# A change to a kernel

A Trainium2 kernel in Tile. Each change is traced through the code before it is run; then its result is given, and at the end why.

## The inputs

From the reference program:

~~~python
kernel_name = 'mk_macaron_d2_jaxref_r8_6e0142'
~~~

The reference program's inputs, by name, type and shape:

~~~text
L0_attn_x: float32 [8, 256, 128]
L0_attn_ln_gamma: float32 [128]
L0_attn_ln_beta: float32 [128]
L0_attn_w_qkv: float32 [128, 3072]
L0_attn_w_out: float32 [1024, 128]
L0_attn_b_out: float32 [128]
L0_ffn_ew: float32 [6, 3]
L0_ffn_act_w: float32 [6]
L0_ffn_We: float32 [20, 128, 128]
L0_ffn_be: float32 [20, 128]
L0_ffn_Wq: float32 [6, 128, 128]
L0_ffn_Wk: float32 [6, 128, 128]
L0_ffn_Wv: float32 [6, 128, 128]
L0_ffn_Wo: float32 [6, 128, 128]
L0_ffn_ln_g: float32 [128]
L0_ffn_ln_b: float32 [128]
L1_attn_in_proj_w: float32 [512, 128]
L1_attn_conv1d_w: float32 [256, 1, 4]
L1_attn_conv1d_bias: float32 [256]
L1_attn_x_proj_w: float32 [96, 256]
L1_attn_dt_proj_w: float32 [256, 64]
L1_attn_dt_proj_b: float32 [256]
L1_attn_A_log: float32 [256, 16]
L1_attn_D: float32 [256]
L1_attn_conv1db_w: float32 [256, 1, 4]
L1_attn_conv1db_bias: float32 [256]
L1_attn_x_projb_w: float32 [96, 256]
L1_attn_dt_projb_w: float32 [256, 64]
L1_attn_dt_projb_b: float32 [256]
L1_attn_A_b_log: float32 [256, 16]
L1_attn_D_b: float32 [256]
L1_attn_out_proj_w: float32 [128, 256]
L1_attn_fft_conv_w: float32 [512, 512, 5]
L1_attn_fft_conv_b: float32 [512]
L1_ffn_gate_w: float32 [128, 8]
L1_ffn_w1: float32 [8, 128, 64]
L1_ffn_w2: float32 [8, 64, 128]
L1_ffn_w3: float32 [8, 128, 64]
~~~

## The kernel

This version passes the check below. Parts that the changes do not touch are left out, as marked.

~~~python
from contextlib import ExitStack
import numpy as np
import concourse.bass as bass
import concourse.tile as tile
from concourse import mybir
from concourse._compat import with_exitstack
from concourse.masks import make_identity
F32 = mybir.dt.float32
BF16 = mybir.dt.bfloat16
AF = mybir.ActivationFunctionType
ALU = mybir.AluOpType
AX = mybir.AxisListType
PSUM = bass.MemoryType.PSUM
P = 128
B, S, D = 8, 256, 128
CT = 512
NCH = B * S // CT
NT = CT // P
NODES = 6
FH, FD = 8, 16
CELL = []
_first = 0
# ... lines 23 to 32 left out
AH, AD = 16, 64
NG = AH // 4
E, EH = 8, 64
DI, DS, DR, K = 256, 16, 64, 4
COLS = {}
# ... lines 38 to 56 left out
NCOLS = _at
def psum(ctx, tc):
    return ctx.enter_context(tc.tile_pool(name="ps", bufs=2, space=PSUM, reuse_waits="tile"))
def ln_stats(nc, pool, nhalf, src, eps):
    n = src.shape[1]
    st = pool.tile([P, n, 6], F32, tag="ln_st", name="ln_st", bufs=2)
    mv = pool.tile([P, n, 2], F32, tag="ln_mv", name="ln_mv", bufs=2)
    for i in range(n):
        nc.vector.bn_stats(st[:, i, :], src[:, i, :])
        nc.vector.bn_aggr(mv[:, i, :], st[:, i, :])
    ve = pool.tile([P, n], F32, tag="ln_ve", name="ln_ve", bufs=2)
    nc.gpsimd.tensor_scalar(ve, mv[:, :, 1], float(eps), None, ALU.add)
    rs = pool.tile([P, n], F32, tag="ln_rs", name="ln_rs", bufs=2)
    nc.gpsimd.tensor_tensor(rs, ve, nhalf[:, 0:n], ALU.pow)
    return mv, rs
def ln_apply(nc, src, dst, mv, rs):
    for i in range(src.shape[1]):
        nc.vector.tensor_scalar(
            dst[:, i, :], src[:, i, :], mv[:, i, 0:1], rs[:, i : i + 1], ALU.subtract, ALU.mult
        )
def layernorm(nc, pool, nhalf, src, dst, eps):
    ln_apply(nc, src, dst, *ln_stats(nc, pool, nhalf, src, eps))
def to_features(nc, ps, ident, src, dst, scale=None, bias=None):
    pt = ps.tile([P, CT], F32, tag="p", name="pt")
    for t in range(NT):
        nc.tensor.transpose(pt[:, t * P : (t + 1) * P], src[:, t, :], ident)
    if scale is None:
        nc.scalar.copy(dst, pt)
    else:
        nc.scalar.activation(dst, pt, AF.Identity, scale=scale, bias=bias)
def ffn_weights(nc, tc, cpool, ident, cols, ins):
    w = {}
    w["qk"] = cpool.tile([P, NODES, 2, P], F32, name="w_qk")
    w["v"] = cpool.tile([P, NODES, P], F32, name="w_v")
    w["res"] = cpool.tile([P, NODES, P], F32, name="w_res")
    w["o"] = cpool.tile([P, NODES, P], F32, name="w_o")
    w["bqk"] = cpool.tile([P, NODES, 2, 2], F32, name="b_qk")
    w["bres"] = cpool.tile([P, NODES], F32, name="b_res")
    w["bres_row"] = cpool.tile([P, P], F32, name="b_res_row")
    w["g"] = cpool.tile([P, P], F32, name="ln_g_row")
    w["b"] = cpool.tile([P, P], F32, name="ln_b_row")
    ew, act = cols[:, COLS["ew"]], cols[:, COLS["act_w"]]
    be = cols[:, COLS["be"]]
    def row(dst, col, scale):
        pr = ps.tile([P, P], F32, tag="p", name="pr")
        nc.tensor.matmul(pr, col.to_broadcast([P, P]), ident, start=True, stop=True)
        nc.vector.tensor_scalar(dst, pr, scale, None, ALU.mult)
    mask = cpool.tile([P, 2], F32, name="head_rows")
    ones = cpool.tile([P, 2], F32, name="ones_rows")
    for g in range(2):
        nc.vector.tensor_reduce(
            mask[:, g : g + 1],
            ident.rearrange("p (j s d) -> p s j d", s=2, d=FD)[:, g],
            AX.XY,
            ALU.add,
        )
        nc.vector.reduce_sum(ones[:, g : g + 1], ident[:, FD * (1 - g) :: 32], axis=AX.X)
    w["mask"] = mask
    with ExitStack() as ctx:
        ps = psum(ctx, tc)
        row(w["g"], cols[:, COLS["ln_g"]], 0.5)
        row(w["b"], cols[:, COLS["ln_b"]], 0.5)
        raw = ctx.enter_context(tc.tile_pool(name="ffn_raw", bufs=1))
        weT = raw.tile([P, NODES, 3, P], F32, name="weT")
        wqk = raw.tile([P, NODES, 2, P], F32, name="wqk_raw")
        wv = raw.tile([P, NODES, P], F32, name="wv_raw")
        wres = raw.tile([P, NODES, P], F32, name="wres_raw")
        wo = raw.tile([P, NODES, P], F32, name="wo_raw")
        nc.sync.dma_start(out=weT, in_=ins["ffn_weT"])
        nc.scalar.dma_start(out=wqk, in_=ins["ffn_wqk"])
        nc.sync.dma_start(out=wv, in_=ins["ffn_wv"])
        nc.scalar.dma_start(out=wres, in_=ins["ffn_weq"])
        nc.sync.dma_start(out=wo, in_=ins["ffn_wo"])
        for c in range(NODES):
            pb = ps.tile([P, 2], F32, tag="c", bufs=1, name="pb")
            for i in range(2):
                e = ew[:, 3 * c + i : 3 * c + i + 1]
                pw = ps.tile([P, P], F32, tag="p", name="pw")
                nc.tensor.matmul(pw, weT[:, c, i, :], wqk[:, c, i, :], start=True, stop=True)
                nc.vector.tensor_scalar(w["qk"][:, c, i, :], pw, e, None, ALU.mult)
                nc.tensor.matmul(
                    pb[:, i : i + 1],
# ... lines 139 to 143 left out
            pw = ps.tile([P, P], F32, tag="p", name="pw")
# ... lines 145 to 148 left out
            for i in range(2):
                e = ew[:, 3 * c + i : 3 * c + i + 1]
                for g in range(2):
# ... lines 152 to 155 left out
                    if i == 1:
                        nc.vector.tensor_tensor(dst, dst, ones[:, g : g + 1], ALU.add)
            nc.vector.tensor_scalar(
                w["res"][:, c, :], wres[:, c, :], ew[:, 3 * c : 3 * c + 1], None, ALU.mult
            )
            nc.vector.tensor_scalar(w["o"][:, c], wo[:, c], act[:, c : c + 1], None, ALU.mult)
            pv = ps.tile([P, 2], F32, tag="p", name="pv")
# ... lines 163 to 165 left out
            bv = raw.tile([P, 1], F32, tag="bv", name="bv", bufs=2)
# ... lines 167 to 171 left out
            )
            nc.vector.tensor_tensor(bres, bres, pv[:, 1:2], ALU.add)
        row(w["bres_row"], w["bres"][:, NODES - 1 : NODES], 1.0)
    return w
def ffn(nc, tc, ident, nhalf, x, w):
    with ExitStack() as ctx:
        ps = psum(ctx, tc)
        pool = ctx.enter_context(tc.tile_pool(name="ffn", bufs=2))
        shifts = []
        for i in range(3):
            z = pool.tile([P, 2, 2, P], F32, name=f"negmax{i}", bufs=1)
            nc.gpsimd.memset(z, 0.0)
            shifts.append(z)
        vas = []
        for i in range(4):
            v = pool.tile([P, 2, FH, 2 * FD], F32, name=f"va{i}", bufs=1)
            nc.gpsimd.memset(v[:, :, :, FD:], 1.0)
            vas.append(v)
        node = [{} for _ in range(NCH)]
        items = [(c, ch, b) for c in range(NODES) for ch in range(NCH) for b in range(2)]
        N = len(items)
        state = [{} for _ in items]
        def start(ch):
            stats = ln_stats(nc, pool, nhalf, x[ch], 1e-5)
            yield
            xn = pool.tile([P, NT, D], F32, tag="xn", name="xn")
            ln_apply(nc, x[ch], xn, *stats)
            yield
            n0 = pool.tile([P, CT], F32, name=f"node_{ch}_in", bufs=1)
            to_features(nc, ps, ident, xn, n0)
            node[ch][-1] = n0
        def pair(first, second):
            pp = ps.tile([P, 2, S], F32, tag="p", name="pp")
            reads = [f(*a, pp[:, i, :]) for i, (f, *a) in enumerate((first, second))]
            for read in reads:
                if read is not None:
                    read()
        def project(n, i, pp):
            if not 0 <= n < N:
                return
            c, ch, b = items[n]
            src = node[ch][CELL[c][1][i]][:, b * S : (b + 1) * S]
            if i < 2:
                nc.tensor.matmul(pp, w["qk"][:, c, i, :], src, start=True, stop=True)
                t = pool.tile([P, 2, S], F32, tag=f"qk{i}", name=f"qk{i}", bufs=4)
                state[n][i] = t
                def read():
                    for g in range(2):
                        nc.scalar.activation(
                            t[:, g, :],
                            pp,
                            AF.Identity,
                            scale=w["mask"][:, g : g + 1],
                            bias=w["bqk"][:, c, i, g : g + 1],
                        )
                return read
            pp = pp.rearrange("p (t h d) -> p t h d", t=2, d=FD)
            for t in range(2):
                nc.tensor.matmul(
# ... lines 231 to 236 left out
            va = vas[n % 4]
            state[n][2] = va
            return lambda: nc.scalar.copy(va[:, :, :, 0:FD], pp)
        def scores(a, b, g, ja, jb):
            todo = []
            for n, j0 in ((b, jb), (a, ja)):
                if not 0 <= n < N:
                    continue
                st = state[n]
                sc = ps.tile([P, 2, 2, S], F32, tag="s", bufs=3, name="sc")
                lhs, rhs = (st[0], st[1]) if n == a else (st[1], st["qa"])
                todo.append((n, j0, sc, lhs, rhs))
            for t in range(2):
                for _, j0, sc, lhs, rhs in todo:
                    for j in range(2):
                        r = slice(32 * (j0 + j), 32 * (j0 + j) + 32)
                        nc.tensor.matmul(
                            sc[:, j, t, :],
                            lhs[r, g, t * P : (t + 1) * P],
                            rhs[r, g, :],
                            start=True,
                            stop=True,
                        )
            for n, j0, sc, _, _ in todo:
                if n == a:
                    sh = state[n].setdefault("sh", shifts[n % 3])
                    to = sh[:, g, :, :].rearrange("p q (j d) -> p j q d", d=32)
                    nc.vector.tensor_reduce(
                        to[:, j0 : j0 + 2, :, FD * (1 - g)], sc, AX.X, ALU.max, negate=True
                    )
                else:
                    ex = pool.tile([P, 2, 2, S], F32, tag="ex", name="ex", bufs=8)
                    nc.scalar.activation(ex, sc, AF.Exp, scale=FD**-0.5)
                    for j in range(2):
                        state[n]["ex", g, j0 + j] = ex[:, j]
        def shift(n, g, pm):
            if not 0 <= n < N:
                return
            st = state[n]
            for qt in range(2):
                nc.tensor.transpose(pm[:, qt * P : (qt + 1) * P], st["sh"][:, g, qt, :], ident)
            if g == 0:
                st["qa"] = pool.tile([P, 2, S], F32, tag="qa", name="qa", bufs=3)
            return lambda: nc.vector.tensor_tensor(
                st["qa"][:, g, :], st[0][:, g, :], pm, ALU.add
            )
        def values(n):
            if not 0 <= n < N:
                return
            st = state[n]
            pc = ps.tile([P, 2, S], F32, tag="p", name="pc")
            for g in range(2):
                for kt in range(2):
                    for j in range(4):
                        nc.tensor.matmul(
                            pc[32 * j : 32 * j + 32, g, :],
                            st[2][:, kt, 2 * j + g, :],
                            st["ex", g, j][:, kt, :],
                            start=(kt == 0),
                            stop=(kt == 1),
                        )
            st["pc"] = pc
        def divide(n, part):
            if not 0 <= n < N:
                return
            st = state[n]
            if part == 0:
                st["tp"] = tp = pool.tile([P, 2, 8, 32], F32, tag="tp", name="tp")
                nc.vector.transpose(
                    tp.rearrange("p g b r -> p (g b r)"), st["pc"].rearrange("p g q -> p (g q)")
                )
                return
            tp = st["tp"]
            rec = pool.tile([P, 2, 8, 1], F32, tag="rec", name="rec")
            nc.vector.reciprocal(rec, tp[:, :, :, FD : FD + 1])
            cn = pool.tile([P, 8, 2, FD], F32, tag="cn", name="cn")
            nc.vector.tensor_tensor(
                cn.rearrange("p b g d -> p g b d"),
                tp[:, :, :, 0:FD],
                rec.to_broadcast([P, 2, 8, FD]),
                ALU.mult,
            )
            st["ctx"] = pool.tile([P, S], F32, tag="ctxT", name="ctxT")
            nc.vector.transpose(st["ctx"], cn.rearrange("p b g d -> p (b g d)"))
        def output(n, pn):
            if not 0 <= n < N:
                return
            c, ch, b = items[n]
            t0 = b * S
            nq, cx = node[ch][CELL[c][1][0]], state[n]["ctx"]
            state[n].clear()
            if c < NODES - 1:
                nc.tensor.matmul(pn, w["res"][:, c, :], nq[:, t0 : t0 + S], start=True, stop=False)
                nc.tensor.matmul(pn, w["o"][:, c, :], cx, start=False, stop=True)
                if b == 0:
                    node[ch][c] = pool.tile([P, CT], F32, name=f"node_{ch}_{c}", bufs=1)
                to = node[ch][c][:, t0 : t0 + S]
                return lambda: nc.scalar.activation(
                    to, pn, AF.Identity, bias=w["bres"][:, c : c + 1]
                )
            pn = pn.rearrange("p (t d) -> p t d", t=2)
            for t in range(2):
                ts = slice(t * P, (t + 1) * P)
                nc.tensor.matmul(
                    pn[:, t, :],
# ... lines 342 to 347 left out
            y = pool.tile([P, 2, D], F32, tag="y", name="y")
            def read():
                nc.vector.tensor_tensor(y, pn, bcast(w["bres_row"], 2), ALU.add)
                last.append((y, x[ch][:, 2 * b : 2 * b + 2, :], ln_stats(nc, pool, nhalf, y, 1e-6)))
            return read
        last = []
        def close():
            while last:
                y, xs, stats = last.pop(0)
                yn = pool.tile([P, 2, D], F32, tag="yn", name="yn")
                ln_apply(nc, y, yn, *stats)
                nc.gpsimd.tensor_tensor(yn, yn, bcast(w["g"], 2), ALU.mult)
                nc.gpsimd.tensor_tensor(xs, xs, bcast(w["b"], 2), ALU.add)
                nc.gpsimd.tensor_tensor(xs, xs, yn, ALU.add)
        starts = [start(ch) for ch in range(NCH)]
        for _ in starts[0]:
            pass
        ordered = {mybir.EngineType.PE, mybir.EngineType.DVE, mybir.EngineType.Activation}
        with tc.manual_schedule(engines=ordered):
            for i in range(-2, N + 3):
                for ch in range(1, NCH):
                    if 2 * ch - 5 <= i:
                        next(starts[ch], None)
                scores(i + 1, i, 0, 0, 2)
                pair((shift, i, 1), (project, i + 2, 0))
                scores(i + 1, i, 0, 2, 0)
                close()
                divide(i - 2, 1)
                values(i - 1)
                scores(i + 1, i, 1, 0, 2)
                divide(i - 1, 0)
                pair((project, i + 2, 1), (shift, i + 1, 0))
                scores(i + 1, i, 1, 2, 0)
                pair((project, i + 1, 2), (output, i - 2))
            close()
def bcast(row, n):
    return row.rearrange("p (o m) -> p o m", o=1).to_broadcast([P, n, row.shape[1]])
def attention(nc, tc, ident, nhalf, x, cols, w):
    with ExitStack() as ctx:
        pool = ctx.enter_context(tc.tile_pool(name="attn", bufs=2))
        ps = psum(ctx, tc)
        sel = pool.tile([P, P], F32, name="sel", bufs=1)
# ... lines 390 to 392 left out
        ones = pool.tile([P, 32], F32, name="ones", bufs=1)
        nc.gpsimd.memset(ones, 1.0)
        shifts = []
        for i in range(3):
            z = pool.tile([P, 2, P], F32, name=f"anegmax{i}", bufs=1)
            nc.gpsimd.memset(z, 0.0)
            shifts.append(z)
        pr = ps.tile([P, P], F32, tag="p", name="pr")
        nc.tensor.matmul(
            pr, cols[:, COLS["b_out"]].to_broadcast([P, P]), ident, start=True, stop=True
        )
        brow = pool.tile([P, P], F32, name="brow", bufs=1)
        nc.vector.tensor_copy(brow, pr)
        items = [(ch, g, b) for ch in range(NCH) for g in range(NG) for b in range(2)]
        N = len(items)
        state = [{} for _ in items]
        chunks = [{} for _ in range(NCH)]
        roped = {}
        def start(ch):
            xn = pool.tile([P, NT, D], F32, tag="xn", name="xn")
            xm = pool.tile([P, NT, D], F32, tag="xm", name="xm")
# ... lines 414 to 422 left out
            xT = pool.tile([P, CT], F32, tag="xT", name="xT")
            to_features(
                nc, ps, ident, xm, xT, scale=cols[:, COLS["gamma"]], bias=cols[:, COLS["beta"]]
            )
            nc.gpsimd.tensor_tensor(x[ch], x[ch], bcast(brow, NT), ALU.add)
            chunks[ch]["xT"] = xT
            chunks[ch]["va"] = pool.tile([P, NT, 2, CT], F32, tag="va", name="va")
        def project(ch, i):
            if not (0 <= ch < NCH and 0 <= i < 2 * NT):
                return
            i, t = i // NT, i % NT
            pv = ps.tile([P, CT], F32, tag="p", name="pv")
# ... lines 435 to 442 left out
        def rope(n, i, half):
            if not 0 <= 2 * n < N:
                return
            ch, g, _ = items[2 * n]
            pp = ps.tile([P, 2, S], F32, tag="p", name="pp")
            nc.tensor.matmul(
                pp, w["qk"[i]][:, g, half, :], chunks[ch]["xT"], start=True, stop=True
            )
            cs = roped.setdefault((n, i), [])
            for name in ("cos", "sin"):
                t = pool.tile([P, 2, S], F32, tag=f"rope{name}", name=f"rope{name}", bufs=3)
                nc.vector.tensor_tensor(t, pp, bcast(w[name], 2), ALU.mult)
                cs.append(t)
            if half == 0:
                return
            c0, s0, c1, s1 = cs
            t = pool.tile([P, 2, 2, S], F32, tag=f"rot{i}", name=f"rot{i}", bufs=3)
            nc.gpsimd.tensor_tensor(t[:, 0], c0, s1, ALU.subtract)
            nc.gpsimd.tensor_tensor(t[:, 1], c1, s0, ALU.add)
            roped[n, i] = t
        def scores(n, shifted):
            if not 0 <= n < N:
                return
            st = state[n]
            q, k = (roped[n // 2, i][:, :, items[n][2], :] for i in range(2))
            lhs, rhs = (k, q) if shifted else (q, k)
            sc = [ps.tile([P, 2, 2, S], F32, tag="s", bufs=3, name="sc") for _ in range(2)]
            for t in range(2):
                for part in range(3 if shifted else 2):
                    for j in range(4):
                        r = slice(32 * j, 32 * j + 32)
                        nc.tensor.matmul(
                            sc[j // 2][:, j % 2, t, :],
                            lhs[r, part, t * P : (t + 1) * P] if part < 2 else sel[r, :],
                            rhs[r, part, :] if part < 2 else st["nm"][r, :],
                            start=(part == 0),
                            stop=(part == (2 if shifted else 1)),
                        )
            for i in range(2):
                if shifted:
                    ex = pool.tile([P, 2, 2, S], F32, tag="ex", name="ex", bufs=4)
                    nc.scalar.activation(ex, sc[i], AF.Exp, scale=AD**-0.5)
                    for j in range(2):
                        st["ex", 2 * i + j] = ex[:, j]
                else:
                    sh = st.setdefault("sh", shifts[n % 3])
                    to = sh.rearrange("p q (j d) -> p j q d", d=32)
                    nc.vector.tensor_reduce(
                        to[:, 2 * i : 2 * i + 2, :, 0], sc[i], AX.X, ALU.max, negate=True
                    )
        def shift(n):
            if not 0 <= n < N:
                return
            pm = ps.tile([P, S], F32, tag="p", name="pm")
            for qt in range(2):
                nc.tensor.transpose(pm[:, qt * P : (qt + 1) * P], state[n]["sh"][:, qt, :], ident)
            nm = pool.tile([P, S], F32, tag="nm", name="nm")
            nc.scalar.copy(nm, pm)
            state[n]["nm"] = nm
        def values(n):
            if not 0 <= n < N:
                return
            st = state[n]
            ch, g, b = items[n]
            va = chunks[ch]["va"]
            pc = ps.tile([P, 2, S], F32, tag="p", name="pc")
            pl = ps.tile([P, S], F32, tag="p", name="pl")
            for part, dst in ((0, pc[:, 0, :]), (1, pc[:, 1, :]), (2, pl)):
                for kt in range(2):
                    for j in range(4):
                        at = (4 * g + j) * AD % CT + 32 * part
                        v = va[:, 2 * b + kt, g // 2, at : at + 32] if part < 2 else ones
                        nc.tensor.matmul(
                            dst[32 * j : 32 * j + 32, :],
                            v,
                            st["ex", j][:, kt, :],
                            start=(kt == 0),
                            stop=(kt == 1),
                        )
            st["tp"] = tp = pool.tile([P, 2, 8, 32], F32, tag="tp", name="tp")
            nc.vector.transpose(
                tp.rearrange("p a b r -> p (a b r)"), pc.rearrange("p a q -> p (a q)")
            )
            st["tl"] = tl = pool.tile([P, 8, 32], F32, tag="tl", name="tl")
            nc.vector.transpose(tl.rearrange("p b r -> p (b r)"), pl)
        def divide(n, part):
            if not 0 <= n < N:
                return
            st = state[n]
            tp = st["tp"]
            if part == 0:
                rec = pool.tile([P, 8, 1], F32, tag="rec", name="rec")
                nc.vector.reciprocal(rec, st["tl"][:, :, 0:1])
                for half in range(2):
                    nc.vector.tensor_tensor(
                        tp[:, half], tp[:, half], rec.to_broadcast([P, 8, 32]), ALU.mult
                    )
                return
            ch, g, b = items[n]
            if b == 0 and g == 0:
                chunks[ch]["ct"] = [
                    pool.tile([P, NG, 2, S], F32, tag=f"ct{i}", name=f"ct{i}") for i in range(2)
                ]
            ct = chunks[ch]["ct"][b]
            nc.vector.transpose(
                ct[:, g].rearrange("p a q -> p (a q)"), tp.rearrange("p a b r -> p (a b r)")
            )
            st.clear()
        def output(n):
# ... lines 552 to 555 left out
            po = ps.tile([P, 2, D], F32, tag="p", name="po")
# ... lines 557 to 567 left out
        per = 2 * NG
        starts = [start(ch) for ch in range(NCH)]
        for _ in starts[0]:
# ... lines 571 to 587 left out
NF = 7 + 132
def experts_and_mixer(nc, tc, ident, nhalf, x, cols, ins, w, store):
# ... lines 590 to 593 left out
    UNITS, LOW = 32, DR + 2 * DS
    with ExitStack() as ctx:
        pool = ctx.enter_context(tc.tile_pool(name="mamba", bufs=1))
        ps = psum(ctx, tc)
        A = pool.tile([P, 2, 2, 4, 4], F32, name="A")
# ... lines 599 to 601 left out
        xT = pool.tile([P, 2, S + 6], F32, name="xT")
# ... lines 603 to 609 left out
        before, after = {}, {}
        def at(slot, f, *a, last=False):
            (after if last else before).setdefault(slot, []).append(lambda: f(*a))
        def bank(shape):
            return ps.tile(shape, F32, tag="p", bufs=1, name="p")
# ... lines 615 to 629 left out
        def transform():
# ... lines 631 to 640 left out
            fold["fw"] = fw = pool.tile([P, 2, 6, D], F32, tag="t3", name="fw")
# ... lines 642 to 644 left out
        def fetch(tap):
            if tap is None:
                fold["FA"] = pool.tile([P, 2, 2 * S], F32, tag="mag", name="s_FA")
                nc.sync.dma_start(out=fold["FA"], in_=ins["s_FA"])
                fold["in_x"] = pool.tile([P, 2, D], F32, tag="mix0", name="s_in_x")
                nc.sync.dma_start(out=fold["in_x"], in_=ins["s_in_x"])
                return
            fold[tap] = pool.tile([P, 4, 2 * DI], F32, tag="f8", name="s_fft", bufs=2)
            nc.sync.dma_start(out=fold[tap], in_=ins["s_fft"][:, tap])
        def conv_weights(tap, i):
# ... lines 655 to 665 left out
            elif tap < 2:
                fold["first", i] = pool.tile([P, 2 * DI], F32, tag="sq", name="first", bufs=2)
# ... lines 668 to 672 left out
        def standard(src, dst, stats):
            rs, shift = stats
            for i in range(src.shape[1]):
                nc.scalar.activation(
                    dst[:, i, :],
                    src[:, i, :],
                    AF.Identity,
                    scale=rs[:, i : i + 1],
                    bias=shift[:, i : i + 1],
                )
        def statistics(src):
            mv, rs = ln_stats(nc, pool, nhalf, src, 1e-5)
            shift = pool.tile([P, src.shape[1]], F32, tag="ln_shift", name="ln_shift", bufs=2)
            nc.gpsimd.tensor_tensor(shift, mv[:, :, 0], rs, ALU.mult)
            nc.gpsimd.tensor_scalar(shift, shift, -1.0, None, ALU.mult)
            return rs, shift
        class Experts:
            def __init__(self, store=None):
                self.store = store
                self.chunks = [{} for _ in range(NCH)]
                self.tiles = [{} for _ in range(NCH * NT)]
            def early(self, n):
# ... lines 695 to 700 left out
                elif i == 1:
                    both = pool.tile([P, 2, CT], F32, tag="dA", name="xn_xT", bufs=4)
# ... lines 703 to 707 left out
            def late(self, n):
# ... lines 709 to 717 left out
                elif i == 2:
# ... lines 719 to 727 left out
                    nmax = pool.tile([P, NT, 1], F32, tag="nmax", name="nmax")
                    nc.vector.tensor_reduce(nmax, pg, AX.X, ALU.max)
                    got["eg"] = eg = pool.tile([P, NT, E], F32, tag="eg", name="eg")
                    nc.vector.tensor_tensor(eg, pg, nmax.to_broadcast([P, NT, E]), ALU.subtract)
                    nc.scalar.activation(eg, eg, AF.Exp)
            def gates(self, got):
                eg = got["eg"]
                den = pool.tile([P, NT, 1], F32, tag="den", name="den")
                nc.vector.tensor_reduce(den, eg, AX.X, ALU.add)
                nc.vector.reciprocal(den, den)
                sc = pool.tile([P, NT, 2 * E], F32, tag="sc", name="sc")
                nc.gpsimd.memset(sc[:, :, E:], -1.0)
                nc.vector.tensor_tensor(sc[:, :, 0:E], eg, den.to_broadcast([P, NT, E]), ALU.mult)
                best = pool.tile([P, NT, 8], F32, tag="best", name="best")
# ... lines 742 to 744 left out
                mark = pool.tile([P, NT, 2 * E], F32, tag="mark", name="mark")
                for t in range(NT):
                    nc.vector.match_replace(mark[:, t, :], best[:, t, :], sc[:, t, :], -2.0)
                got["gate"] = gate = pool.tile([P, NT, E, 1], F32, tag="gate", name="gate", bufs=2)
# ... lines 749 to 751 left out
            def hidden(self, n):
# ... lines 753 to 755 left out
                ph = ps.tile([P, 2, E, EH], F32, tag="u", name="ph")
# ... lines 757 to 760 left out
                h = pool.tile([P, 2, E, EH], F32, tag="h", name="hid", bufs=2)
                gate = got["gate"][:, t : t + 1, :, :].to_broadcast([P, 2, E, EH])
                nc.vector.tensor_tensor(h, ph, gate, ALU.mult)
                both = pool.tile([P, 2, 4, P], F32, tag="hc", name="sg_hT", bufs=4)
# ... lines 765 to 767 left out
                self.tiles[n]["both"] = both
            def turn(self, n, pa):
                if not 0 <= n < NCH * NT:
                    return
                both = self.tiles[n]["both"]
                for k in range(4):
                    nc.tensor.transpose(pa[:, 0, k * P : (k + 1) * P], both[:, 0, k, :], ident)
                nc.scalar.copy(both[:, 1].rearrange("p k l -> p (k l)"), pa[:, 0, :])
            def close(self, n, pa):
                if not 0 <= n < NCH * NT:
                    return
                c, t = n // NT, n % NT
                hT = self.tiles[n]["both"][:, 1]
                for k in range(4):
                    nc.tensor.matmul(
                        pa[:, 1, 0:D], hT[:, k, :], w["w2"][:, k, :], start=(k == 0), stop=(k == 3)
                    )
                xt = x[c][:, t, :]
                nc.vector.scalar_tensor_tensor(xt, pa[:, 1, 0:D], 0.5, xt, ALU.mult, ALU.add)
                self.tiles[n].clear()
                if t == NT - 1 and self.store is not None:
                    self.store(c)
            def step(self, n):
                self.early(n)
                self.hidden(n)
                if 0 <= n - 1 < NCH * NT or 0 <= n - 2 < NCH * NT:
                    pa = ps.tile([P, 2, CT], F32, tag="a", bufs=1, name="pa")
                    self.close(n - 2, pa)
                    self.turn(n - 1, pa)
                self.late(n)
        def normalize(ch, part):
            got = gots[ch]
            h = part % 2
            xh = x[ch][:, 2 * h : 2 * h + 2, :]
            if part < 2:
                got["stats", h] = statistics(xh)
                return
            if h == 0:
                got["xn"] = pool.tile([P, NT, D], F32, tag="xn", name="xn")
            standard(xh, got["xn"][:, 2 * h : 2 * h + 2, :], got["stats", h])
        def features(ch):
            pt = bank([P, 2, S])
            for t in range(NT):
                nc.tensor.transpose(
                    pt[:, t // 2, t % 2 * P : (t % 2 + 1) * P], gots[ch]["xn"][:, t, :], ident
                )
            nc.scalar.copy(xTm, pt)
        def gate(ch, t):
            got = gots[ch]
            if t == 0:
                got["sz"] = pool.tile([P, 2, CT], F32, tag="sz", name="sz", bufs=3)
            pz = bank([P, 2, S])
            nc.tensor.matmul(
                pz, w["inT"][:, DI + t * P : DI + (t + 1) * P], xTm, start=True, stop=True
            )
            nc.scalar.copy(got["sz"][:, t, :], pz.rearrange("p b l -> p (b l)"))
        def convolve(ch, t, r):
            got = gots[ch]
            if r == 0:
                got["u", t] = pool.tile([P, 2, CT], F32, tag=f"u{t}", name=f"u{t}", bufs=1 + t)
# ... lines 828 to 839 left out
        def exponentials():
            nc.scalar.preload_act_table_set("natural_log_exp_and_others")
        def silu(*tiles):
            for f in tiles:
                v, bias = f()
                if bias is None:
                    nc.scalar.activation(v, v, AF.Silu)
                else:
                    nc.scalar.activation(v, v, AF.Silu, bias=bias)
            exponentials()
        def ranks(ch, r):
            got = gots[ch]
            if r == 0:
                got["low"] = pool.tile([LOW, 2, CT], F32, tag="low", name="low")
            px = bank([P, CT])[0:LOW, :]
            for t in range(2):
                nc.tensor.matmul(
                    px, w["xproj"][:, r, t, :], got["u", t][:, r, :], start=(t == 0), stop=(t == 1)
                )
            nc.scalar.copy(got["low"][:, r, :], px)
        def rows(ch, r, k):
            got = gots[ch]
            name = "BC"[k]
            got[name, r] = to = pool.tile([P, CT], F32, tag=f"{name}{r}", name=f"{name}{r}")
            n = DR + DS * k
            for d in range(P // DS):
                nc.sync.dma_start(out=to[DS * d : DS * (d + 1)], in_=got["low"][n : n + DS, r, :])
        def steps(ch, t, r):
            got = gots[ch]
            if r == 0:
                got["dl", t] = pool.tile([P, 2, CT], F32, tag=f"dl{t}", name=f"dl{t}")
                got["ab"] = pool.tile([P, 2, CT], F32, tag="ab", name="ab")
# ... lines 872 to 882 left out
        def softplus(ch):
            ab = gots[ch]["ab"]
            nc.scalar.activation(ab, ab, AF.Exp, scale=-1.0)
            nc.scalar.activation(ab, ab, AF.Ln, bias=1.0)
        def delta(ch, t, part):
# ... lines 888 to 893 left out
            du = pool.tile([P, 2, CT], F32, tag=f"du{t}", name=f"du{t}")
# ... lines 895 to 900 left out
        def unit(n):
            s = n % UNITS
            return n // UNITS, s // 16, s // 8 % 2, s // 2 % 4, s % 2
        units = [{} for _ in range(NCH * UNITS)]
        N = len(units)
        def spread(n, m):
            todo = []
            if 0 <= n < N:
                ch, t, r, i, jp = unit(n)
                pU = ps.tile([P, 2, CT], F32, tag="u", name="pU")
                todo.append((pU, gots[ch]["du", t][:, r, :], i, 2 * (1 - jp)))
                units[n]["dB"] = pU
            if 0 <= m < N:
                ch, t, r, i, jp = unit(m)
                pA = ps.tile([P, 2, CT], F32, tag="a", bufs=1, name="pA")
# ... lines 916 to 922 left out
            if 0 <= m < N:
                ch, t, r, i, jp = unit(m)
                dA = pool.tile([P, 2, CT], F32, tag="dA", name="dA", bufs=4)
# ... lines 926 to 931 left out
        def feed(n):
            if not 0 <= n < N:
                return
            ch, t, r, i, jp = unit(n)
            dB = units[n]["dB"]
            nc.vector.tensor_tensor(dB, dB, bcast(gots[ch]["B", r], 2), ALU.mult)
        def scan(n):
            if not 0 <= n < N:
                return
            ch, t, r, i, jp = unit(n)
            st = units[n]
            h = pool.tile([P, 2, CT], F32, tag="h", name="h", bufs=2)
            hf, af, bf = (v.rearrange("p t l -> p (t l)") for v in (h, st["dA"], st["dB"]))
            if r == 1:
                hf, af, bf = (v[:, ::-1] for v in (hf, af, bf))
            nc.vector.tensor_tensor_scan(hf, af, bf, 0.0, ALU.mult, ALU.add)
            st["hc"] = hc = pool.tile([P, 2, CT], F32, tag="hc", name="hc", bufs=4)
            nc.gpsimd.tensor_tensor(hc, h, bcast(gots[ch]["C", r], 2), ALU.mult)
        def skip(ch, t, r):
            got = gots[ch]
            if r == 0:
                got["y", t] = ps.tile([P, CT], F32, tag="y", bufs=1, name="py")
            nc.tensor.matmul(
                got["y", t], w["D"][:, 2 * r + t, :], got["u", t][:, r, :], start=(r == 0), stop=False
            )
# ... lines 957 to 970 left out
        def frequencies(ch, b):
            got = gots[ch]
            if b == 0:
                got["xe"] = pool.tile([P, 2, 2, NF], F32, tag="xe", name="xe")
            pf = bank([P, 2, NF])
            for lt in range(2):
                nc.tensor.matmul(
                    pf, got["xn"][:, 2 * b + lt, :], w["FT"][:, lt, :], start=(lt == 0), stop=(lt == 1)
                )
            nc.scalar.copy(got["xe"][:, :, b, :], pf)
        def pairs(ch, o):
            got = gots[ch]
            M = NF - 4
            if o == 1:
                got["sd"] = pool.tile([P, 2, 2, 2, 2, M], F32, tag="f8", name="sd", bufs=2)
            lo, hi = (got["xe"][:, :, :, v : v + M] for v in (2 - o, 2 + o))
            for k, op in enumerate((ALU.add, ALU.subtract)):
                nc.gpsimd.tensor_tensor(got["sd"][:, k, o - 1], hi, lo, op)
        def mix(ch, co, odd):
            got = gots[ch]
            M = NF - 4
# ... lines 992 to 1001 left out
            got["mix", odd] = m = pool.tile([P, 2, M], F32, tag=f"mix{odd}", name=f"mix{odd}")
            nc.scalar.copy(m, pm)
        def mirror(ch, co):
            got = gots[ch]
            if co == 0:
                got["sc"] = pool.tile([P, 4, 2, S], F32, tag="f8", name="fsc", bufs=2)
            sc = got["sc"][:, co]
            e, o = got["mix", 0], got["mix", 1]
            nc.gpsimd.tensor_tensor(sc[:, :, 0:3], e[:, :, 0:3], o[:, :, 0:3], ALU.add)
            nc.gpsimd.tensor_tensor(sc[:, :, 3:129], e[:, :, 9:135], o[:, :, 9:135], ALU.add)
            nc.gpsimd.tensor_tensor(
                sc[:, :, 255:128:-1], e[:, :, 7:134], o[:, :, 7:134], ALU.subtract
            )
        def halves(ch, k):
            got = gots[ch]
            if k == 0:
                got["sp"] = pool.tile([P, 2, 2, 2, S], F32, tag="f8", name="sp", bufs=2)
            v = got["sc"].rearrange("p (c t) b l -> p t c b l", t=2)
            nc.gpsimd.tensor_tensor(
                got["sp"][:, k], v[:, 0], v[:, 1], (ALU.add, ALU.subtract)[k]
            )
        def product(dst, re, im, e):
            nc.tensor.matmul(dst, re, w["G"][:, e, 0, :], start=True, stop=False)
            nc.tensor.matmul(dst, im, w["G"][:, e, 1, :], start=False, stop=True)
        def over_channels(ch, b, kt):
            got = gots[ch]
            if b == kt == 0:
                got["t3"] = pool.tile([P, 2, 4, 2 * S], F32, tag="t3", name="t3")
            p3 = bank([P, 2, S])
            ks = slice(kt * P, (kt + 1) * P)
            for e in range(2):
                product(p3[:, e, :], got["sp"][:, e, 0, b, ks], got["sp"][:, e, 1, b, ks], e)
            nc.scalar.copy(got["t3"][:, b, kt, :], p3.rearrange("p e c -> p (e c)"))
        def folds(ch, b, k):
            t3 = gots[ch]["t3"][:, b]
            nc.gpsimd.tensor_tensor(
                t3[:, 2 + k, :], t3[:, 0, :], t3[:, 1, :], (ALU.add, ALU.subtract)[k]
            )
        def over_tokens(ch, b, e):
            got = gots[ch]
            if b == e == 0:
                got["mag"] = pool.tile([P, 2, 2, S], F32, tag="mag", name="mag")
# ... lines 1044 to 1047 left out
            sq = pool.tile([P, 2, 2, P], F32, tag="sq", name="sq", bufs=2)
# ... lines 1049 to 1055 left out
        def magnitude(ch):
            nc.scalar.activation(gots[ch]["mag"], gots[ch]["mag"], AF.Sqrt)
            exponentials()
        def largest(ch):
            got = gots[ch]
            got["z"] = z = pool.tile([P, 4], F32, tag="zmax", name="zmax", bufs=2)
            nc.vector.tensor_reduce(
                z, got["sz"].rearrange("p t (b l) -> p (t b) l", b=2), AX.X, ALU.max
            )
            got["za"] = za = pool.tile([P, 4], F32, tag="za", name="za", bufs=2)
            nc.vector.scalar_tensor_tensor(za, z, -1.0, z, ALU.mult, ALU.max)
        def moments(ch, t):
            got = gots[ch]
            if t == 0:
                got["mv"] = pool.tile([P, 4, 2], F32, tag="f_mv", name="f_mv")
            st = pool.tile([P, 2, 6], F32, tag="f_st", name="f_st", bufs=2)
# ... lines 1072 to 1078 left out
            z2 = pool.tile([P, 4], F32, tag="z2", name="z2")
            nc.gpsimd.tensor_tensor(z2, z, z, ALU.mult)
            ve = pool.tile([P, 4], F32, tag="f_ve", name="f_ve")
            nc.gpsimd.tensor_tensor(ve, z2, mv[:, :, 1], ALU.mult)
            nc.gpsimd.tensor_scalar(ve, ve, 1e-5, None, ALU.add)
            got["rs"] = rs = pool.tile([P, 4], F32, tag="f_rs", name="f_rs")
            nc.gpsimd.tensor_tensor(rs, ve, nhalf[:, 0:4], ALU.pow)
            nc.gpsimd.tensor_tensor(rs, rs, got["za"], ALU.mult)
            got["shift"] = shift = pool.tile([P, 4], F32, tag="f_shift", name="f_shift")
            nc.gpsimd.tensor_tensor(shift, mv[:, :, 0], rs, ALU.mult)
            nc.gpsimd.tensor_scalar(shift, shift, -1.0, None, ALU.mult)
        def whiten(ch, t):
            got = gots[ch]
            for b in range(2):
                i = 2 * t + b
                m = got["mag"][:, t, b, :]
                nc.scalar.activation(
                    m,
                    m,
                    AF.Identity,
                    scale=got["rs"][:, i : i + 1],
                    bias=got["shift"][:, i : i + 1],
                )
        def weigh(ch, t):
            sz = gots[ch]["sz"][:, t, :]
            nc.vector.tensor_tensor(sz, gots[ch]["y", t], sz, ALU.mult)
        def join(ch):
            got = gots[ch]
            nc.gpsimd.tensor_tensor(
                got["sz"], got["sz"], got["mag"].rearrange("p t b l -> p t (b l)"), ALU.add
            )
        def output(ch):
# ... lines 1111 to 1121 left out
            o = pool.tile([P, NT, D], F32, tag="sq", name="o", bufs=2)
            nc.scalar.copy(o, po)
            nc.gpsimd.tensor_tensor(x[ch], x[ch], o, ALU.add)
        def u_of(ch, t):
            return lambda: (gots[ch]["u", t], None)
        def sz_of(ch):
            return lambda: (gots[ch]["sz"], None)
        def sc_of(ch, co):
            return lambda: (gots[ch]["sc"][:, co], fft_b[:, co : co + 1])
# ... lines 1131 to 1145 left out
        for ch in range(NCH):
# ... lines 1147 to 1236 left out
SHAPES = {
# ... lines 1238 to 1267 left out
def tile_kernel(ctx: ExitStack, tc: tile.TileContext, ins, out):
    nc = tc.nc
    cpool = ctx.enter_context(tc.tile_pool(name="const", bufs=1))
    def load(pool, names, prefix):
        got = {}
        for i, name in enumerate(names):
            src = ins[prefix + name]
            got[name] = pool.tile(list(src.shape), F32, name=prefix + name)
            (nc.sync, nc.scalar)[i % 2].dma_start(out=got[name], in_=src)
        return got
    x = []
    for ch in range(NCH):
        t = cpool.tile([P, NT, D], F32, name=f"x{ch}")
        nc.sync.dma_start(out=t, in_=ins["x"][:, ch * NT : (ch + 1) * NT, :])
        x.append(t)
    cols = cpool.tile([P, NCOLS], F32, name="cols")
    nc.scalar.dma_start(out=cols, in_=ins["cols"])
    ident = cpool.tile([P, P], F32, name="ident")
    make_identity(nc, ident)
    nhalf = cpool.tile([P, NT], F32, name="nhalf")
    nc.gpsimd.memset(nhalf, -0.5)
    w_moe = load(cpool, ("gate", "w1", "w3", "w2"), "m_")
    def store(ch):
        nc.sync.dma_start(out=out[:, ch * NT : (ch + 1) * NT, :], in_=x[ch])
    with tc.tile_pool(name="w_ffn", bufs=1) as fp:
        w_ffn = ffn_weights(nc, tc, fp, ident, cols, ins)
        with tc.tile_pool(name="w_attn", bufs=1) as wp:
# ... lines 1295 to 1298 left out
    with tc.tile_pool(name="w_mixer", bufs=1) as wp:
        w = load(wp, ("inT", "xproj", "dtT", "outT", "FT", "G", "sel", "ysel"), "s_")
        w["conv"] = wp.tile([P, 2, 5, 2 * DI], F32, name="w_conv")
        w["inK"] = wp.tile([P, 2, 2, K, P], F32, name="w_inK")
        w["D"] = wp.tile([P, 4, P], F32, name="w_D")
# ... lines 1304 to 1306 left out
    def tiles(a):
        return np.moveaxis(a.reshape(-1, P, *a.shape[1:]), 0, 1)
# ... lines 1309 to 1322 left out
    for at, name in ((0, "q"), (n, "k")):
# ... lines 1324 to 1339 left out
    def both(name, other):
        return i["L1_attn_" + name], i["L1_attn_" + other]
# ... lines 1342 to 1367 left out
    def put(name, v):
        cols[:, COLS[name]] = v.reshape(v.shape[0], -1)
# ... lines 1370 to 1387 left out
def kernel(**inputs):
# ... lines 1389 to 1393 left out
    for name, shape in SHAPES.items():
        assert arrays[name].shape == shape, (name, arrays[name].shape)
        ins[name] = nc.dram_tensor(name, list(shape), F32, kind="ExternalInput").ap()
    out = nc.dram_tensor("out", [P, NCH * NT, D], F32, kind="ExternalOutput").ap()
# ... lines 1398 to 1400 left out
    got = np.moveaxis(r.results[0]["out"], 0, 1)
    return np.ascontiguousarray(got).reshape(B, S, D)
~~~

## The check

Each version is built for the chip and then run in the instruction-level simulator with its race detector on. The run must end, and the outputs must be finite and agree with the reference within bounds. A version can fail by a data race, a semaphore race, a deadlock, NaN or inf, wrong values, a read of memory that it has not written, or a refusal by the build. The simulator fills memory that was never written with NaN and refuses most reads of bytes that still belong to an earlier tile. Tile gives a tile its slot at its first write; tiles of one tag take their slots in the order in which the code first writes them, while other ready work may be reordered; a deadlock over slots is found when the kernel is built.

## Change 1, to the kernel above

~~~diff
--- before.py
+++ after.py
@@ -179,7 +179,7 @@
         pool = ctx.enter_context(tc.tile_pool(name="ffn", bufs=2))
         shifts = []
         for i in range(3):
-            z = pool.tile([P, 2, 2, P], F32, name=f"negmax{i}", bufs=1)
+            z = pool.tile([P, 2, 32], F32, name=f"negmax{i}", bufs=1)
             nc.gpsimd.memset(z, 0.0)
             shifts.append(z)
         vas = []
@@ -213,7 +213,7 @@
             src = node[ch][CELL[c][1][i]][:, b * S : (b + 1) * S]
             if i < 2:
                 nc.tensor.matmul(pp, w["qk"][:, c, i, :], src, start=True, stop=True)
-                t = pool.tile([P, 2, S], F32, tag=f"qk{i}", name=f"qk{i}", bufs=4)
+                t = pool.tile([P, 2, S], F32, tag=f"qk{i}", name=f"qk{i}", bufs=5)
                 state[n][i] = t
                 def read():
                     for g in range(2):
@@ -243,59 +243,60 @@
                 if not 0 <= n < N:
                     continue
                 st = state[n]
-                sc = ps.tile([P, 2, 2, S], F32, tag="s", bufs=3, name="sc")
-                lhs, rhs = (st[0], st[1]) if n == a else (st[1], st["qa"])
-                todo.append((n, j0, sc, lhs, rhs))
+                todo.append((n, j0, (st[0], st[1]) if n == a else (st[1], st[0])))
+                if n == b:
+                    ex = pool.tile([P, 2, 2, S], F32, tag="ex", name="ex", bufs=8)
+                    st["ex", g, jb // 2] = ex
+            got = []
             for t in range(2):
-                for _, j0, sc, lhs, rhs in todo:
+                for n, j0, (lhs, rhs) in todo:
+                    sc = ps.tile([P, 2, S], F32, tag="s", bufs=6, name="sc")
+                    got.append((n, t, sc))
                     for j in range(2):
                         r = slice(32 * (j0 + j), 32 * (j0 + j) + 32)
                         nc.tensor.matmul(
-                            sc[:, j, t, :],
+                            sc[:, j, :],
                             lhs[r, g, t * P : (t + 1) * P],
                             rhs[r, g, :],
                             start=True,
                             stop=True,
                         )
-            for n, j0, sc, _, _ in todo:
+            for n, t, sc in got:
                 if n == a:
                     sh = state[n].setdefault("sh", shifts[n % 3])
-                    to = sh[:, g, :, :].rearrange("p q (j d) -> p j q d", d=32)
-                    nc.vector.tensor_reduce(
-                        to[:, j0 : j0 + 2, :, FD * (1 - g)], sc, AX.X, ALU.max, negate=True
+                    to = sh[:, t, 4 * g + ja : 4 * g + ja + 2]
+                    nc.vector.tensor_reduce(to, sc, AX.X, ALU.max, negate=True)
+                else:
+                    nc.scalar.activation(ex[:, t], sc, AF.Exp, scale=FD**-0.5)
+        def shift(n):
+            if not 0 <= n < N:
+                return
+            st = state[n]
+            turned = pool.tile([P, 2, 32], F32, tag="turned", name="turned", bufs=2)
+            nc.vector.transpose(
+                turned.rearrange("p t r -> p (t r)"), st["sh"].rearrange("p t c -> p (t c)")
+            )
+            for g in range(2):
+                to = st[0][FD * (1 - g) :: 32, g, :].rearrange("p (t b r) -> p b t r", b=4, r=32)
+                for b in range(4):
+                    nc.sync.dma_start(
+                        out=to[:, b], in_=turned[32 * b + 4 * g : 32 * b + 4 * g + 4]
                     )
-                else:
-                    ex = pool.tile([P, 2, 2, S], F32, tag="ex", name="ex", bufs=8)
-                    nc.scalar.activation(ex, sc, AF.Exp, scale=FD**-0.5)
-                    for j in range(2):
-                        state[n]["ex", g, j0 + j] = ex[:, j]
-        def shift(n, g, pm):
+        def values(n, g):
             if not 0 <= n < N:
                 return
             st = state[n]
-            for qt in range(2):
-                nc.tensor.transpose(pm[:, qt * P : (qt + 1) * P], st["sh"][:, g, qt, :], ident)
             if g == 0:
-                st["qa"] = pool.tile([P, 2, S], F32, tag="qa", name="qa", bufs=3)
-            return lambda: nc.vector.tensor_tensor(
-                st["qa"][:, g, :], st[0][:, g, :], pm, ALU.add
-            )
-        def values(n):
-            if not 0 <= n < N:
-                return
-            st = state[n]
-            pc = ps.tile([P, 2, S], F32, tag="p", name="pc")
-            for g in range(2):
-                for kt in range(2):
-                    for j in range(4):
-                        nc.tensor.matmul(
-                            pc[32 * j : 32 * j + 32, g, :],
-                            st[2][:, kt, 2 * j + g, :],
-                            st["ex", g, j][:, kt, :],
-                            start=(kt == 0),
-                            stop=(kt == 1),
-                        )
-            st["pc"] = pc
+                st["pc"] = ps.tile([P, 2, S], F32, tag="p", name="pc")
+            for kt in range(2):
+                for j in range(4):
+                    nc.tensor.matmul(
+                        st["pc"][32 * j : 32 * j + 32, g, :],
+                        st[2][:, kt, 2 * j + g, :],
+                        st["ex", g, j // 2][:, kt, j % 2, :],
+                        start=(kt == 0),
+                        stop=(kt == 1),
+                    )
         def divide(n, part):
             if not 0 <= n < N:
                 return
@@ -364,21 +365,22 @@
             pass
         ordered = {mybir.EngineType.PE, mybir.EngineType.DVE, mybir.EngineType.Activation}
         with tc.manual_schedule(engines=ordered):
-            for i in range(-2, N + 3):
+            for i in range(-3, N + 3):
                 for ch in range(1, NCH):
-                    if 2 * ch - 5 <= i:
+                    if 2 * ch - 6 <= i:
                         next(starts[ch], None)
-                scores(i + 1, i, 0, 0, 2)
-                pair((shift, i, 1), (project, i + 2, 0))
-                scores(i + 1, i, 0, 2, 0)
+                shift(i + 1)
+                scores(i + 2, i, 0, 0, 2)
                 close()
                 divide(i - 2, 1)
-                values(i - 1)
-                scores(i + 1, i, 1, 0, 2)
+                pair((project, i + 3, 0), (project, i + 1, 2))
+                scores(i + 2, i, 0, 2, 0)
+                values(i - 1, 0)
+                scores(i + 2, i, 1, 0, 2)
+                values(i - 1, 1)
                 divide(i - 1, 0)
-                pair((project, i + 2, 1), (shift, i + 1, 0))
-                scores(i + 1, i, 1, 2, 0)
-                pair((project, i + 1, 2), (output, i - 2))
+                scores(i + 2, i, 1, 2, 0)
+                pair((project, i + 3, 1), (output, i - 2))
             close()
 def bcast(row, n):
     return row.rearrange("p (o m) -> p o m", o=1).to_broadcast([P, n, row.shape[1]])
~~~

### Trace

**Step 1. The hunks.**
- H1: `negmax{i}` shrinks from `[P, 2, 2, P]` to `[P, 2, 32]`, still zeroed by `memset`.
- H2: tags `qk0`, `qk1` go from 4 to 5 slots.
- H3a: `scores`: `ex` is allocated first and indexed `[t, j]`; `sc` becomes `[P, 2, S]`, tag `s`, `bufs=6`, one tile per `(n, t)`; the exp pass reads `st[0]` for `qa`; maxima go to column `4g + ja + j`.
- H3b: `shift`: DVE transpose into `turned`, then 8 DMAs into rows of `st[0]`; PE transposes and `qa` removed.
- H3c: `values` split by `g`.
- H4: loop starts at -3; calls reordered.

**Step 2. PSUM space.** Old `sc`: 2·2·256·4 = 4096 B, 2 banks, ×3 = 6 banks. New `sc`: 2·256·4 = 2048 B, 1 bank, ×6 = 6 banks. Tag `p`: 2 slots of 1 bank. Total 8 of 8, unchanged. SBUF: `qk` +4096 B, `turned` +512 B, `qa` −6144 B, `negmax` −5376 B; a net decrease.

**Step 3. Which row tiles write which bank?** `r = slice(32*(j0+j), 32*(j0+j)+32)` slices `lhs` and `rhs`, K = 32. The Trainium skill (TensorE: Matmul & The Clock Gate) states that the row tile follows the operands' start partition, and that K=32 matmuls in distinct row groups run concurrently, starting about 4 ns apart.

Passing code: `sc[:, j, t, :]` begins at byte j·2048 + t·1024. So j = 0 fills the first bank and j = 1 the second; the two `t` writes in a bank use the same `r`. One row tile per bank.

New code: `sc[:, j, :]` begins at byte j·1024 of a 2048 B tile, so both `j` share one bank. First trip with work: i = -2, `scores(0, -2, 0, 0, 2)`. Only `a = 0` is valid, j0 = 0, t = 0:
- matmul 1: rows 0–31, output bytes 0–1023, partitions 0–127;
- matmul 2: rows 32–63, output bytes 1024–2047, same bank, partitions 0–127.

The output has M = 128 (`t*P:(t+1)*P`), so both cover all four quadrants. Middle trip i = 10 (N = 48): n = 10 writes rows 64–95 and 96–127 into one bank, n = 12 rows 0–31 and 32–63 into another. Last scoring trip i = 47: n = 47 alone, same pairing.

Does anything order the pair? They are consecutive in `for j in range(2)`. The second reads `st[0]`, `st[1]`, not the first's output, and the columns are disjoint, so no data dependence exists. `manual_schedule` fixes the queue order; Tile gives two PE instructions queue order only and leaves writes of different row tiles into one bank to the author. In-order start and completion does not prevent overlap. The Trainium skill (PSUM — Partial Sum Buffer) states that different row tiles may not access one bank at the same time, that software must synchronise them, and that such writes raise the collision error at 4 or more fp32 columns; here there are 256. Finding: an unordered bank conflict in every `sc` tile, independent of schedule.

**Step 4. Written-bits in `sc`.** Both matmuls have `start=True, stop=True`; the second clears bits, not data, and nothing accumulates. In `pc`, g = 1 starts after g = 0 finished both `kt`; each `j` owns a quadrant. No partial sum is lost.

**Step 5. Slots of tag `s`.** One call takes at most 4 tiles (2 `t` × 2 items) of 6. Their readers follow in the same call and need only `sh` or an `ex` slot. Closed, subject to step 6.

**Step 6. Slots of `ex`, `p`, `qk`, `va`.**
- `ex` (8): item i takes 4 in trip i; item i−1's 4 are read by `values(i-1, 0)` and `values(i-1, 1)` in that trip. Peak ≤ 8. In the reader loop `ex` names the tile of `n == b`, the only user of the `else` branch.
- `p` (2): per trip `pp`, `pc`, `pp`. The first `pp` is read inside `pair`; `pc` is freed by `divide(i-1, 0)` before the second. `start` takes `pt` at the head of a trip and copies it out at once. No cycle.
- `qk0` (5): item i+3 is written after the first `scores`, while i, i+1, i+2 are live: 4. `qk1`: i+3 comes after the last read of i. Both fit.
- `vas[n % 4]`: written trip n−1, read trip n+1; n+4 writes in trip n+3.

**Step 7. Producers before first reads.** `node[ch][-1]` exists after the third `next`: trips 2ch−6, −5, −4. Item 2ch is projected at i+3 = 2ch, trip 2ch−3; ch = 1 gives −2, then −1. Node outputs: item n needs item n−8 at the closest, written in trip n−6, projected in n−3. `scores` with a = i+2 reads `st[0]`, `st[1]` written in trip i−1. `shift(i+1)` reads `sh` filled by four calls in trip i−1. `state[n].clear()` runs in trip n+2, after `values` (n+1) and `divide(n, 1)`. Every name is set in time.

**Step 8. Shift indices.** `sh[q, t, 4g+j']`, j' = 0..3, columns 0–7; 8–31 hold the memset zero. The 32×32 block transpose of `[128, 64]` gives `turned[32b+c, t, r] = sh[32b+r, t, c]`. Source `turned[32b+4g : +4]` is `[4, 2, 32]`. Destination: partitions 16(1−g) + 32j', columns t·128 + b·32 + r, `to[:, b]` is `[4, 2, 32]`. Query = t·128 + 32b + r on both sides. These are the rows where `ones` uses `ident[:, FD*(1-g)::32]`, and the old column `FD*(1-g)`. The old path added onto the row; the new overwrites it, equal if the masked row was zero. The `bqk` lines are partly left out. The indices match.

**Step 9. Legality and order of the DMAs.** SBUF→SBUF, fp32 both sides, no cast, issued from SP. The partition step of 32 sits in dim 0 of the destination, and later dims stay inside the row; runs are 32 contiguous elements. Whether the builder accepts a stepped partition dim for a DMA destination, the Trainium skill does not say; the question stays open. The 8 DMAs write disjoint elements. They must follow the max-pass reads of `st[0]` (trip n−2) and precede the exp-pass reads (trip n); Tile draws those edges from tile accesses, as for `turned` and for `shifts[n % 3]`, rewritten in trip n+1. Removed with the old `shift`: waits on `pm` and `qa`, among others.

**Step 10. Weighing.** Slots, names and indices close. The stepped DMA destination is a possible refusal that no printed line establishes; the builder might also report the bank conflict itself. The fault of step 3 is certain: two row tiles write one bank back to back with nothing between them, first in trip i = −2, before any `shift` DMA runs. The forecast is a PSUM bank conflict reported as a race.

Verdict before the run: it fails with a data race (chance of passing: 10 in 100).

### Result

The version failed with a data race.

~~~text
PsumBankConflict: PSUM bank conflict (core 0): PE WRITE(sc_396) and the earlier PE WRITE(sc_396) both use PSUM bank 2, partitions 0-31, and nothing orders them: the earlier instruction is PE instruction #52 and engine PE is only synchronized with PE instructions through #51. PSUM collision: two Tensor Engine matmuls from different row tiles (stationary operands at SBUF partitions 0 and 32, tiling mode 32x128) write the same PSUM bank quadrant (partitions 0-127 and 0-127) without ordering. The PE array runs different row tiles of one tiling mode concurrently; on trn2 this is NRT error 1004 (PSUM_COLLISION) at 4 or more fp32 columns per matmul and silently wrong sums at 1-2 columns.
Prior Instruction I-397 :  PE Matmult wait:S[Activation_49]>=4 out=[dt.float32@sc_396_set:[[512, 128], [1, 256]]] in=[dt.float32@qk1_374_set:[[512, 32], [1, 256]], dt.float32@qk0_369_set:[[512, 32], [1, 128]]] start_tensor_calc=True stop_tensor_calc=True tile_size=(32, 128) tile_position=(0, 0) 
Current Instruction I-398 :  PE Matmult out=[dt.float32@sc_396_set+256:[[512, 128], [1, 256]]] in=[dt.float32@qk1_374_set+16384:[[512, 32], [1, 256]], dt.float32@qk0_369_set+16384:[[512, 32], [1, 128]]] start_tensor_calc=True stop_tensor_calc=True tile_size=(32, 128) tile_position=(32, 0)  update:S[PE_49]+=2
~~~

## Trying a fix

Step 3 found this fault: both writes named in the message, I-397 at `tile_position=(0, 0)` and I-398 at `tile_position=(32, 0)`, go to `sc_396` in bank 2, the second at `+256`. A repair must give each `j` its own bank, keeping six one-bank slots.

~~~diff
--- before.py
+++ after.py
@@ -248,25 +248,26 @@
                     ex = pool.tile([P, 2, 2, S], F32, tag="ex", name="ex", bufs=8)
                     st["ex", g, jb // 2] = ex
-            got = []
+            got = [
+                (n, j0, j, lhs, rhs, ps.tile([P, 2, S], F32, tag="s", bufs=6, name="sc"))
+                for n, j0, (lhs, rhs) in todo
+                for j in range(2)
+            ]
             for t in range(2):
-                for n, j0, (lhs, rhs) in todo:
-                    sc = ps.tile([P, 2, S], F32, tag="s", bufs=6, name="sc")
-                    got.append((n, t, sc))
-                    for j in range(2):
-                        r = slice(32 * (j0 + j), 32 * (j0 + j) + 32)
-                        nc.tensor.matmul(
-                            sc[:, j, :],
-                            lhs[r, g, t * P : (t + 1) * P],
-                            rhs[r, g, :],
-                            start=True,
-                            stop=True,
-                        )
-            for n, t, sc in got:
+                for _, j0, j, lhs, rhs, sc in got:
+                    r = slice(32 * (j0 + j), 32 * (j0 + j) + 32)
+                    nc.tensor.matmul(
+                        sc[:, t, :],
+                        lhs[r, g, t * P : (t + 1) * P],
+                        rhs[r, g, :],
+                        start=True,
+                        stop=True,
+                    )
+            for n, _, j, _, _, sc in got:
                 if n == a:
                     sh = state[n].setdefault("sh", shifts[n % 3])
-                    to = sh[:, t, 4 * g + ja : 4 * g + ja + 2]
+                    to = sh[:, :, 4 * g + ja + j]
                     nc.vector.tensor_reduce(to, sc, AX.X, ALU.max, negate=True)
                 else:
-                    nc.scalar.activation(ex[:, t], sc, AF.Exp, scale=FD**-0.5)
+                    nc.scalar.activation(ex[:, :, j], sc, AF.Exp, scale=FD**-0.5)
         def shift(n):
             if not 0 <= n < N:
~~~

Each `sc` tile is now one bank written only by one row tile, once for each `t`; `values` still finds `ex` as key tile, then `j`. A call holds at most 4 of 6 slots, so no slot cycle appears. The maxima and exponentials are now written with a stride, which is legal. The main remaining risk is what the race hid: the DMAs into every 32nd partition of `st[0]`, and the assumption that those rows held zero. Chance of passing: 82 in 100.

The patched version passed the check.

The pass confirms that one row tile per `sc` bank removes the conflict in the simulator; it was not run on a chip. The patch cures the fault without adding a wait between the matmuls of two row tiles. The sentence that a repair must give each `j` its own bank was too strict: an explicit order between the two matmuls would also meet the rule. Each `sc` tile is now read only after both `t` writes, so reading the `t = 0` half while `t = 1` is filled is given up. That the `st[0]` rows held zero rests on left-out lines; the run bears it out for this check only.

## Why change 1 failed

The Trainium skill (PSUM — Partial Sum Buffer) and the message agree on the deciding rule: different row tiles of one tiling mode may not write one bank in the same 32-partition quadrant at once, and software must order such writes. In the original kernel the same slicing was safe because `sc[:, j, t, :]` gave each `j` a bank of its own. The fault would count on a chip too: that page reports error 1004 at 4 or more fp32 columns (not run on a chip).

The trace in hindsight. Step 3 decided it. Step 7 misdates one start: `range(-3, N + 3)` opens at i = -3, so for ch = 1 the three `next` calls fall in trips -3, -2 and -1, and the third is in trip -1, not -2. That call stands at the head of the trip, before `pair((project, i + 3, 0), (project, i + 1, 2))`, so the node is still set in time.

Step 9's doubt about the stepped DMA destination is settled for the builder and simulator: the build went through, and the patched version keeps `shift` unchanged; not run on a chip. Step 10's doubt that the builder might report the conflict is settled: the build did not refuse it. The trace named no second fault. Steps 7 and 8 rested on left-out lines: "needs item n−8 at the closest" on `CELL`, "equal if the masked row was zero" on the `bqk` lines; the patched version bears both out for the check only.

To carry over. When a change shrinks or re-indexes a PSUM tile written by matmuls whose operands are sliced at different 32-partition offsets, compute the bank and the 32-partition quadrants of each output slice. Row tiles of one tiling mode whose outputs would share a bank and a quadrant need separate banks or quadrants, or an explicit order.
